# A change to a kernel

A Trainium2 kernel in raw Bass. Each change is traced through the code before it is run; then its result is given, and at the end why.

## The inputs

The reference program's inputs, by name, type and shape:

~~~text
L0_attn_x: float32 [8, 512, 128]
L0_ffn_weight: float32 [128, 128]
L1_attn_w_qkv: float32 [3072, 128]
L1_attn_w_out: float32 [128, 1024]
L1_attn_b_out: float32 [128]
L1_attn_ln_g: float32 [64]
L1_attn_ln_b: float32 [64]
L1_attn_w1: float32 [16, 64]
L1_attn_b1: float32 [16]
L1_attn_w2: float32 [1, 16]
L1_attn_b2: float32 [1]
L1_ffn_attn_norm_w: float32 [128]
L1_ffn_ffn_norm_w: float32 [128]
L1_ffn_wq: float32 [128, 128]
L1_ffn_wk: float32 [32, 128]
L1_ffn_wv: float32 [32, 128]
L1_ffn_wo: float32 [128, 128]
L1_ffn_gate_w: float32 [8, 128]
L1_ffn_expert_w: float32 [8, 128, 128]
~~~

## The kernel

This version passes the check below. Parts that the changes do not touch are left out, as marked.

~~~python
import concourse.bass as bass
from concourse import mybir
from contextlib import ExitStack
FP32 = mybir.dt.float32
BF16 = mybir.dt.bfloat16
ALU = mybir.AluOpType
ACT = mybir.ActivationFunctionType
AX = mybir.AxisListType
B, S, D = 8, 512, 128
R = 4
SEG = 64
TILES = B * R
CT = 8
CHUNKS = TILES // CT
DH, HEADS = 64, 16
PROJ = 16
TOP_K = 32
NSEL = 2 * TOP_K + 2
LOWEST = -3e38
HD4, KV4, NE = 8, 4, 8
KVD = KV4 * HD4
VW = 32
QT = S // 128
# ... lines 24 to 26 left out
LEAD = 3
# ... lines 28 to 32 left out
class Phase:
    def __init__(self, nc, ctx, tag=""):
        self.nc, self.ctx, self.tag, self.all_sems = nc, ctx, tag, []
    def sb(self, name, shape, dt=FP32):
        return self.ctx.enter_context(self.nc.sbuf_tensor(self.tag + name, shape, dt))
    def ps(self, name, shape, dt=FP32):
        return self.ctx.enter_context(self.nc.psum_tensor(self.tag + name, shape, dt))
    def sem(self, name):
        self.all_sems.append(self.nc.alloc_semaphore(name=self.tag + name))
        return self.all_sems[-1]
# ... lines 43 to 45 left out
    def sems(self, names):
        return {n: self.sem(n) for n in names.split()}
def dilated_and_ternary_phase(nc, top, dram):
    with ExitStack() as ctx:
        ph = Phase(nc, ctx, "a_")
        sm = ph.sems(
            "s1_std s1_ostd s1_orstd s2_std s2_ostd s3_std s3_qstd s1_stats s1_mv s1_rstd s1_norm s1_n s1_nT_psum s1_nT s1_scores s1_E s1_sum s1_O s1_ostats s1_omv "
            "s1_sq s1_var s1_onorm s1_y s1_x "
            "s2_stats s2_mv s2_rstd s2_norm s2_n s2_nT_psum s2_nT s2_xh s2_absmax s2_scale s2_rscale s2_ratio s2_q "
            "s2_qT_psum s2_qT s2_O s2_ostats s2_omv s2_sq s2_var s2_ors s2_ors2 s2_onorm s2_y s2_x s2_rounded "
            "s3_stats s3_mv s3_rstd s3_norm s3_n s3_nT_psum s3_nT s3_qm s3_qstats s3_qmv s3_qrstd s3_qnorm s3_z "
# ... lines 57 to 61 left out
        x_in = [ph.sem(f"x_in{c}") for c in chunks]
        score_kept = ph.sem("score_kept")
# ... lines 64 to 86 left out
        PS = [ph.ps(f"PS{c}", [128, CT, D]) for c in chunks]
# ... lines 88 to 96 left out
        with nc.Block() as block:
            @block.sync
            def _(sp):
                for loads, sem in ((FIRST, "loaded_first"), (OTHERS, "loaded")):
                    for name, dst in loads:
                        sp.dma_start(dst[:], dram[name]).then_inc(sm[sem], 16)
                for c in chunks:
                    sp.wait_ge(sm["s3_score"], done[c])
                    sp.dma_start(dram["scores"][:, 2 * S * c:2 * S * c + 2 * S],
                                 score[c][:, :, :, :].rearrange("a b p r -> a (b p r)")).then_inc(score_kept, 16)
                sp.wait_ge(score_kept, 16 * CHUNKS)
            @block.vector
            def _(dve):
                def stats(src, c, k, s, width=D):
                    for t in range(CT):
                        last = nc.vector.bn_stats(st[c][:, t, :], src(t))
# ... lines 113 to 264 left out
            def _(act):
                def normalise(dst, src, c, k):
                    for t in range(CT):
                        last = nc.scalar.activation(dst(t), src(t), ACT.Identity, bias=nb[c][:, t:t + 1],
                                                    scale=rs[c][:, t:t + 1])
                    return last
                def deviation(s, src, c, ready, eps=True):
                    act.wait_ge(sm[ready], done[c])
                    nc.scalar.activation(std[c][:, :], src(c), ACT.Sqrt,
# ... lines 274 to 345 left out
            def _(pool):
# ... lines 347 to 356 left out
            def _(pe):
                def transposes(dst, src, ident, n=CT):
                    for t in range(n):
                        last = nc.tensor.transpose(dst(t), src(t), ident)
                    return last
                def mm(out, lhsT, rhs, start=True, stop=True):
                    return nc.tensor.matmul(out, lhsT, rhs, start=start, stop=stop)
# ... lines 364 to 371 left out
                for c in chunks:
                    pe.wait_ge(sm["s1_nT"], done[c])
                    for t in range(CT):
                        last = mm(PS[c][:, t, :], nT[c][:, t, :], nT[c][:, t, :])
                    last.then_inc(sm["s1_scores"], 1)
                for c in chunks:
                    pe.wait_ge(sm["s1_E"], done[c])
                    for t in range(CT):
                        last = mm(PS[c][:, t, :], expS[c][:, t, :], n[c][:, t, :])
# ... lines 381 to 385 left out
                for c in chunks:
                    pe.wait_ge(sm["s2_nT"], done[c])
                    for t in range(CT):
                        last = mm(PS[c][:, t, :], nT[c][:, t, :], top.hadamard[:, :])
# ... lines 390 to 395 left out
                for c in chunks:
                    pe.wait_ge(sm["s2_qT"], done[c])
                    for t in range(CT):
                        for j in range(3):
                            last = mm(PS[c][:, t, :], qT[c][:, t, :], top.ternT[:, j, :], j == 0, j == 2)
# ... lines 401 to 405 left out
                for c in chunks:
# ... lines 407 to 409 left out
                    for t in range(CT):
                        last = mm(PS[c][:, t, 0:DH], nT[c][:, t, :], top.w_qmeanT[:, :])
# ... lines 412 to 416 left out
                for c in chunks:
                    pe.wait_ge(sm["s3_H"], done[c])
                    for a in range(2):
                        last = mm(PS[c][0:PROJ, 4 * a:4 * a + 4, :], top.w1T[:, :], HT[c][:, S * a:S * a + S])
                    last.then_inc(sm["s3_pre"], 1)
                for c in chunks:
                    pe.wait_ge(sm["s3_hidden"], done[c])
                    for a in range(2):
                        last = mm(PS[c][0:1, 4 * a:4 * a + 4, :], top.w2T[:, :], u[c][:, S * a:S * a + S])
                    last.then_inc(sm["s3_score_psum"], 1)
        ph.close()
def gated_attention_phase(nc, top, dram):
    with ExitStack() as ctx:
        ph = Phase(nc, ctx, "b_")
        sm = ph.sems(
            "scores_in top8 replaced mask_row zeroed tok_psum tok mask_bf exp_gate gate_den gate rank_psum rank_sub "
            "rank rank_rows_psum rank_rows rank_wide selT plain sel gather_psum nonsel bars gathered "
            "qk_psum qk_out qk_out_a v_psum v_out c_psum c_out yuc_psum yu_copy yu dy "
            "dots_psum diag_d diag_a dmax dmax0 centred probs em dsum den rden probs_n blocks "
            "O_psum O_out Y_psum Y")
        NQ = TILES // 16
        SC = [ph.sb(f"SC{j}", [B, S]) for j in range(3)]
        top8 = ph.sb("top8", [B, 8])
        mask_row = ph.sb("mask_row", [B, S])
# ... lines 441 to 446 left out
        rank_rows = ph.sb("rank_rows", [B, S], BF16)
# ... lines 448 to 452 left out
        V = ph.sb("V", [128, NQ, HEADS * DH])
# ... lines 454 to 463 left out
        P0 = ph.ps("P0", [128, 4, 512])
        P1 = ph.ps("P1", [128, 4, 512])
# ... lines 466 to 468 left out
        with nc.Block() as block:
            @block.sync
            def _(sp):
                sp.dma_start(SC[0][:, :], dram["scores"].rearrange("a (b s) -> (a b) s", b=B))\
                    .then_inc(sm["scores_in"], 16)
            @block.gpsimd
            def _(pool):
# ... lines 476 to 479 left out
            def _(dve):
                dve.wait_ge(sm["scores_in"], 16)
                for t in range(TOP_K // 8):
                    src = SC[0] if t == 0 else SC[1 + (t - 1) % 2]
                    if t:
                        dve.wait_ge(sm["replaced"], t)
                    nc.vector.max(top8[:, :], src[:, :]).then_inc(sm["top8"], 1)
                    dve.wait_ge(sm["top8"], t + 1)
                    nc.vector.match_replace(SC[1 + t % 2][:, :], top8[:, :], src[:, :], LOWEST)\
# ... lines 489 to 531 left out
                nc.vector.tensor_scalar(means[:, 0, :], G[:, :, NSEL - 1], 1.0 / S, None, ALU.mult)
                nc.vector.tensor_scalar(means[:, 1, :], G[:, :, NSEL - 2], 1.0 / (S - TOP_K), None, ALU.mult)\
# ... lines 534 to 542 left out
                nc.vector.tensor_copy(V[:, :, :], P1[:, :, :].rearrange("p (Q a) n -> p Q (a n)", a=2))\
# ... lines 544 to 552 left out
                for Q in range(NQ):
                    dve.wait_ge(sm["dots_psum"], Q + 1)
                    dots = (P0, P1)[Q][:, :, :].rearrange("p a (h k) -> p (a h) k", k=128)
                    for j in range(2):
                        rows = slice(32 * j, 32 * j + 32)
                        last = nc.vector.tensor_copy(diag[Q][rows, :, :], dots[rows, :, rows])
# ... lines 559 to 568 left out
                for Q in range(NQ):
# ... lines 570 to 572 left out
                    nc.vector.scalar_tensor_tensor(out=dsum[Q][:, :], in0=em[Q][:, :], scalar=float(S - TOP_K),
# ... lines 574 to 582 left out
                    for j in range(4):
                        rows = slice(32 * j, 32 * j + 32)
                        last = nc.vector.transpose(PT[Q][rows, :, rows], diag[Q][rows, :, :])
# ... lines 586 to 594 left out
            def _(act):
# ... lines 596 to 598 left out
                nc.scalar.activation(QK[:, HALF:, :, :], P0[:, :, :].rearrange("p i (k t) -> p i k t", k=2), ACT.Copy)\
                    .then_inc(sm["qk_out_a"], 1)
                for Q in range(NQ):
                    act.wait_ge(sm["dots_psum"], Q + 1)
                    dots = (P0, P1)[Q][:, :, :].rearrange("p a (h k) -> p (a h) k", k=128)
                    for j in range(2, 4):
                        rows = slice(32 * j, 32 * j + 32)
                        last = nc.scalar.activation(diag[Q][rows, :, :], dots[rows, :, rows], ACT.Copy)
# ... lines 607 to 613 left out
            def _(pe):
                def mm(out, lhsT, rhs, start=True, stop=True):
                    return nc.tensor.matmul(out, lhsT, rhs, start=start, stop=stop)
                pe.wait_ge(sm["mask_row"], 1)
                for k, src in enumerate((SC[0], mask_row)):
                    by_r = src[:, :].rearrange("b (p r) -> b r p", r=R)
# ... lines 620 to 624 left out
                mm(P1[:, 0, 0:R * B], top.lower[:, :], mask_bf[:, :, :], True, False)
                for r in range(1, R):
                    for r2 in range(r):
                        last = mm(P1[:, 0, r * B:r * B + B], top.ones_bf[:, :], mask_bf[:, r2, :], False,
# ... lines 629 to 636 left out
                for b in range(B):
                    pe.wait_ge(sm["sel"], b + 1)
                    for r in range(R):
                        last = mm(P0[:, b // 4, 128 * (b % 4):128 * (b % 4) + NSEL], top.N3[:, R * b + r, :],
# ... lines 641 to 643 left out
                for Q in range(NQ):
                    last = mm(P1[:, 2 + Q, :], top.batch_rows_bf[:, Q, :], rank_rows[:, :])
# ... lines 646 to 648 left out
                for half in range(2):
                    for i in range(HALF):
                        for k in range(2):
                            w = k * HEADS * DH + (half * HALF + i) * 128
                            last = mm((P1, P0)[half][:, i, 256 * k:256 * k + 256], top.w_qkvT[:, w:w + 128],
# ... lines 654 to 656 left out
                for Q in range(NQ):
                    for a in range(2):
                        w = 2 * HEADS * DH + 512 * a
                        last = mm(P1[:, 2 * Q + a, :], gv[:, 4 * Q:4 * Q + 4, :], top.w_qkvT[:, w:w + 512])
                last.then_inc(sm["v_psum"], 1)
                pe.wait_ge(sm["qk_out_a"], 1)
                for i in range(HEADS // 2):
                    w = 2 * HEADS * DH + 128 * i
                    last = mm(P0[:, 0, 16 * i:16 * i + 16], top.w_qkvT[:, w:w + 128], means[:, :, :])
                last.then_inc(sm["c_psum"], 1)
                pe.wait_ge(sm["c_out"], 1)
                for k in range(2):
                    for i in range(HEADS // 2):
                        last = mm(P0[0:B, 1, D * k:D * k + D], mv_[:, i, B * k:B * k + B], top.w_outT[:, i, :],
                                  i == 0, i == HEADS // 2 - 1)
                last.then_inc(sm["yuc_psum"], 1)
                for Q in range(NQ):
# ... lines 674 to 678 left out
                    for h in range(HEADS):
                        rows = slice(DH * (h % 2), DH * (h % 2) + DH)
                        at = place(h)
                        last = mm(dots[:, at // 4, 128 * (at % 4):128 * (at % 4) + 128],
                                  QK[rows, h // 2, 0, 128 * Q:128 * Q + 128], QK[rows, h // 2, 1, 128 * Q:128 * Q + 128])
                    last.then_inc(sm["dots_psum"], 1)
                for Q in range(NQ):
# ... lines 686 to 688 left out
                    for h in range(HEADS):
                        rows = slice(DH * (h % 2), DH * (h % 2) + DH)
                        last = mm(P0[rows, h // 8, 128 * (h // 2 % 4):128 * (h // 2 % 4) + 128],
                                  V[:, Q, DH * h:DH * h + DH], PT[Q][:, place(h), :])
# ... lines 693 to 696 left out
                    for i in range(HEADS // 2):
                        mm(P0[:, 2, 0:D], OT[:, i, :], top.w_outT[:, i, :], i == 0, False)
                    mm(P0[:, 2, 0:D], top.batch_rows[:, Q, :], dY[:, :], False, True)
                    mm(P0[:, 2, D:2 * D], top.batch_rows[:, Q, :], yu[:, :]).then_inc(sm["Y_psum"], 1)
        ph.close()
def projection_phase(nc, top, dram):
    with ExitStack() as ctx:
        ph = Phase(nc, ctx, "c_")
        sm = ph.sems("y_psum y_stats y_mv y_std y_rstd y_norm y x stats mv var2 std rstd norm nb2 a n4 aT_psum aT "
                     "q_psum k_psum v_psum q1 k1 qr kr q2 k2 q3 k3 v_ready zeroed")
        stored = [ph.sem(f"stored{c}") for c in range(2)]
        two = range(2)
        a = [ph.sb(f"a{c}", [128, CT, D]) for c in two]
        y = [ph.sb(f"y{c}", [128, CT, D]) for c in two]
        aT = [ph.sb(f"aT{c}", [128, 2, S]) for c in two]
        Qp = [ph.sb(f"Qp{c}", [128, 3, 2, S], BF16) for c in two]
        Qr = [ph.sb(f"Qr{c}", [128, 2, S]) for c in two]
        Kp = [ph.sb(f"Kp{c}", [KVD, 3, 2, S], BF16) for c in two]
        Kr = [ph.sb(f"Kr{c}", [KVD, 2, S]) for c in two]
# ... lines 716 to 720 left out
        PA = [ph.ps(f"PA{c}", [128, CT, D]) for c in two]
        PB = [ph.ps(f"PB{c}", [128, CT, D]) for c in two]
        X, N4 = top.X, top.N4
        n_stored = [0, 0]
        with nc.Block() as block:
            @block.sync
            def _(sp):
                for k in range(CHUNKS):
                    c = k % 2
                    sp.wait_ge(sm["q3"], k + 1)
                    sp.wait_ge(sm["k3"], k + 1)
                    for b in two:
                        entry = 2 * k + b
                        for slot, n, qpart, kpart in PAIRS:
                            sp.dma_start(dram["q_store"](entry, slot, n), Qp[c][:, qpart:qpart + n, b, :])\
                                .then_inc(stored[c], 16)
                            sp.dma_start(dram["k_store"](entry, slot, n),
                                         Kp[c][:, kpart:kpart + 1, b, :].broadcast_to([KVD, n, S]))\
                                .then_inc(stored[c], 16)
                            n_stored[c] += 2
                for c in two:
                    sp.wait_ge(stored[c], 16 * n_stored[c])
            @block.gpsimd
            def _(pool):
                nc.gpsimd.memset(top.V4[:, :, :, HD4:VW], 0.0).then_inc(sm["zeroed"], 1)
                pool.wait_ge(sm["zeroed"], 1)
                nc.gpsimd.memset(top.V4[:, :, :, HD4:HD4 + 1], 1.0).then_inc(sm["zeroed"], 1)
                for k0 in range(0, CHUNKS, 2):
# ... lines 749 to 754 left out
                    for k in (k0, k0 + 1):
                        c = k % 2
                        for dst, src, s1, s2 in ((Kp, Kr, "k2", "k3"), (Qp, Qr, "q2", "q3")):
                            pool.wait_ge(sm[s1], k + 1)
                            nc.gpsimd.tensor_tensor(dst[c][:, 2, :, :], src[c][:, :, :], dst[c][:, 1, :, :],
                                                    ALU.subtract).then_inc(sm[s2], 1)
            @block.vector
            def _(dve):
                def stats(src, c, k, s):
                    for t in range(CT):
                        last = nc.vector.bn_stats(st[c][:, t, :], src(t))
# ... lines 766 to 803 left out
                def chunk_p(k):
# ... lines 805 to 814 left out
                    nc.vector.tensor_copy(top.V4[:, CT * k:CT * k + CT, :, 0:HD4],
                                          PB[c][:, 0:2, :].rearrange("p a (t g d) -> p (a t) g d", t=4, g=KV4))\
# ... lines 817 to 821 left out
            @block.scalar
            def _(act):
                for k0 in range(0, CHUNKS, 2):
                    for k in (k0, k0 + 1):
                        c = k % 2
                        act.wait_ge(sm["y_mv"], k + 1)
                        nc.scalar.activation(std[c][:, 0, :], mv[c][:, :, 1], ACT.Sqrt, bias=top.eps[:, :])\
                            .then_inc(sm["y_std"], 1)
                    for k in (k0, k0 + 1):
                        c = k % 2
                        act.wait_ge(sm["y_norm"], k + 1)
                        for t in range(CT):
                            last = nc.scalar.activation(y[c][:, t, :], PA[c][:, t, :], ACT.Identity,
                                                        bias=nb[c][:, 0, t:t + 1], scale=rs[c][:, 0, t:t + 1])
                        last.then_inc(sm["y"], 1)
                    for k in (k0, k0 + 1):
                        c = k % 2
                        act.wait_ge(sm["var2"], k + 1)
                        nc.scalar.activation(std[c][:, :, :], nb[c][:, :, :], ACT.Sqrt).then_inc(sm["std"], 1)
                        act.wait_ge(sm["norm"], k + 1)
                        for t in range(CT):
                            last = nc.scalar.activation(a[c][:, t, :], X[:, CT * k + t, :], ACT.Identity,
                                                        bias=nb[c][:, 1, t:t + 1], scale=rs[c][:, 1, t:t + 1])
                        last.then_inc(sm["a"], 1)
                    for k in (k0, k0 + 1):
                        c = k % 2
                        kp = PA[c][0:KVD, :, :].rearrange("p (b n) t -> p b (n t)", b=2)
                        qp = PB[c][:, :, :].rearrange("p (b n) t -> p b (n t)", b=2)
                        for part, rest, ps, s0, s1, sr, s2 in ((Kp, Kr, kp, "k_psum", "k1", "kr", "k2"),
                                                               (Qp, Qr, qp, "q_psum", "q1", "qr", "q2")):
                            act.wait_ge(sm[s0], k + 1)
                            if k >= 2:
                                act.wait_ge(stored[c], 16 * 12 * (k // 2))
                            nc.scalar.activation(part[c][:, 0, :, :], ps, ACT.Copy).then_inc(sm[s1], 1)
                        for part, rest, sr, s2 in ((Kp, Kr, "kr", "k2"), (Qp, Qr, "qr", "q2")):
                            act.wait_ge(sm[sr], k + 1)
                            nc.scalar.activation(part[c][:, 1, :, :], rest[c][:, :, :], ACT.Copy).then_inc(sm[s2], 1)
            @block.tensor
            def _(pe):
                def mm(out, lhsT, rhs, start=True, stop=True):
                    return nc.tensor.matmul(out, lhsT, rhs, start=start, stop=stop)
                for k0 in range(0, CHUNKS, 2):
                    for k in (k0, k0 + 1):
                        c = k % 2
                        if k >= 2:
                            pe.wait_ge(sm["kr"], k - 1)
                        for t in range(CT):
                            b, r = 2 * k + t // R, t % R
                            rows = slice(TOP_K * (b % 4), TOP_K * (b % 4) + TOP_K)
                            mm(PA[c][:, t, :], top.selT[b // 4][rows, 128 * r:128 * r + 128],
                               top.Y[b // 4][rows, :], True, False)
                            last = mm(PA[c][:, t, :], top.first_row[rows, :], top.yU[b // 4][rows, :], False, True)
                        last.then_inc(sm["y_psum"], 1)
                    for k in (k0, k0 + 1):
                        c = k % 2
                        pe.wait_ge(sm["a"], k + 1)
                        for t in range(CT):
                            last = nc.tensor.transpose(PA[c][:, t, :], a[c][:, t, :], top.ident[:, :])
                        last.then_inc(sm["aT_psum"], 1)
                    for k in (k0, k0 + 1):
                        c = k % 2
                        pe.wait_ge(sm["aT"], k + 1)
                        if k >= 2:
                            pe.wait_ge(sm["v_ready"], k - 1)
                        for b in range(2):
                            last = mm(PA[c][0:KVD, R * b:R * b + R, :], top.wk4T[:, :], aT[c][:, b, :])
                        last.then_inc(sm["k_psum"], 1)
                        for b in range(2):
                            last = mm(PB[c][:, R * b:R * b + R, :], top.wq4T[:, :], aT[c][:, b, :])
                        last.then_inc(sm["q_psum"], 1)
                    for k in (k0, k0 + 1):
                        c = k % 2
                        pe.wait_ge(sm["qr"], k + 1)
                        for t in range(CT):
                            last = mm(PB[c][:, t // 4, KVD * (t % 4):KVD * (t % 4) + KVD],
                                      aT[c][:, t // 4, 128 * (t % 4):128 * (t % 4) + 128], top.wv4T[:, :])
                        last.then_inc(sm["v_psum"], 1)
        ph.close()
def causal_attention_phase(nc, top, dram):
    with ExitStack() as ctx:
# ... lines 902 to 914 stand in the diff
        mT = [ph.sb(f"mT{c}", [3 * HEADS, S], BF16) for c in two]
        P = [ph.sb(f"P{k}", [128, 2, PAIRW]) for k in range(4)]
# ... lines 917 to 927 stand in the diff
        half = lambda a, n: slice(64 * a, 64 * a + n)
        ORDER = [8 * a + i for i in range(HEADS // 2) for a in two]
        P_AT = (0, 512, 896, 1152)
        def wait(eng, sem, value):
            if value > 0:
                eng.wait_ge(sem, value)
        def steps(step):
            for n in range(B):
                step(n, n // 2, n % 2, n < B - 1)
        def fills(pair):
            places = [2 * (pair + LEAD) + j for j in two]
            return [(1 + k // HEADS, k % HEADS, f) for f in range(3) for k in places]
        def others(n, m, c, ahead):
            return (n + 1, m + c, 1 - c) if ahead == 1 else (n + 2, m + 1, c)
        def fills_of(n, pair, unit):
            return [(ahead, k, f) for ahead, k, f in fills(pair)[2 * unit:2 * unit + 2] if n + ahead < B]
        def turn(pair, unit, at):
            g, off = divmod(3 * (pair - 2) + unit - 1 - at, 6)
            return None if off else (0 if g >= 0 else 1, g % NG)
        def turns(n, pair, unit, at):
            got = turn(pair, unit, at)
            if got is None or (got[0] == 0 and n == B) or (got[0] == 1 and n == 0):
                return []
            return [(n - got[0], got[1], got[0])]
# ... lines 952 to 958 stand in the diff
                def load_stack(b, c, u):
                    for a in two:
                        sp.dma_start(Qs[c][half(a, ROWS), 4 * u:4 * u + 4, :], dram["q_load"](b, 8 * a + 4 * u, 4))\
# ... lines 962 to 969 stand in the diff
                    sp.wait_ge(rows_stored[c], 16 * m + 16)
                    for a in two:
                        at = 64 * a + ROWS
                        sp.dma_start(Qs[c][at:at + 3, :, :], dram["m_load"](c, a))\
# ... lines 974 to 981 stand in the diff
                        max_rows(n + 1, m if c == 0 else m + 1, 1 - c)
                        if n + 2 < B:
                            sp.wait_ge(sm["ST"], n * NT + NT)
                            load_stack(n + 2, c, 1)
                sp.wait_ge(sm["ones"], 2)
# ... lines 987 to 993 stand in the diff
            def _(pool):
                def step(n, m, c, more):
                    for pair in range(HEADS // 2):
                        for unit in range(3):
                            pool.wait_ge(sm["P"], n * NT + 3 * pair + unit + 1)
                            for at in ((P_AT[0],), (P_AT[1],), P_AT[2:])[unit]:
                                view = P[pair % 4][:, :, at:at + 128]
                                last = nc.gpsimd.affine_select(out=view, in_=view, compare_op=ALU.is_ge, fill=0.0,
                                                               base=0, pattern=[[0, 2], [1, 128]],
                                                               channel_multiplier=-1)
                            last.then_inc(sm["masked"], 1)
                for c in two:
                    nc.gpsimd.memset(Ks[c][:, :, :], 1.0).then_inc(sm["ones"], 1)
                steps(step)
            @block.vector
            def _(dve):
                def maxima(n, c, some):
# ... lines 1011 to 1017 stand in the diff
                                out=out_[:, at:at + w], in0=src[:, at:at + w], in1=wide_mask[:, 512 - w:512],
                                scale=1.0, scalar=LOWEST, op0=ALU.add, op1=ALU.max,
                                accum_out=mx[c][:, q, h:h + 1])
                        last.then_inc(sm["S_max"], 1)
                def split(n, c):
                    dve.wait_ge(sm["S_max"], n * NS + NS)
                    nc.vector.tensor_scalar(m3[c][:, :, 0, :], mx[c][:, :, :], -1.0, None, ALU.mult)\
                        .then_inc(sm["part1"], 1)
                    dve.wait_ge(sm["part1"], n + 1)
                    nc.vector.scalar_tensor_tensor(out=rest[c][:, 0, :, :], in0=mx[c][:, :, :], scalar=-1.0,
                                                   in1=m3[c][:, :, 0, :], op0=ALU.mult, op1=ALU.subtract)\
                        .then_inc(sm["rest1"], 1)
                    dve.wait_ge(sm["rest1"], n + 1)
                    nc.vector.tensor_copy(m3[c][:, :, 1, :], rest[c][:, 0, :, :]).then_inc(sm["part2"], 1)
                    dve.wait_ge(sm["part2"], n + 1)
                    nc.vector.tensor_tensor(m3[c][:, :, 2, :], rest[c][:, 0, :, :], m3[c][:, :, 1, :], ALU.subtract)\
# ... lines 1034 to 1040 stand in the diff
                        at = HD4 * (2 * g + i)
                        last = nc.vector.tensor_tensor(
                            top.O4[:, bass.ds(n * QT, QT), :].rearrange("p q (a x) -> p q a x", a=2)
                            [:, :, :, at:at + HD4], o[:, :, i, :, 0:HD4],
                            rden[:, :, i, :].rearrange("p q (a o) -> p q a o", o=1)
                            .broadcast_to([128, QT, 2, HD4]), ALU.mult)
                    last.then_inc(sm["O_tok"], 1)
                def step(n, m, c, more):
                    for pair in range(HEADS // 2):
# ... lines 1050 to 1061 stand in the diff
                maxima(0, 0, everything)
                split(0, 0)
                maxima(1, 1, everything[:6 * LEAD])
                steps(step)
                for pair, unit in LAST_TURNS:
                    for b, g, _ in turns(B, pair, unit, 5):
                        divide(b, g)
            @block.scalar
# ... lines 1070 to 1077 stand in the diff
                    nc.scalar.activation(OT[g % 2][:, :], pO[:, :], ACT.Copy).then_inc(sm["O_sb"], 1)
                def step(n, m, c, more):
                    for pair in range(HEADS // 2):
                        for unit in range(3):
                            act.wait_ge(sm["ST"], n * NT + 3 * pair + unit + 1)
                            if unit == 0:
                                wait(act, sm["PV"], n * NG + pair // 2 - 1)
                            w = 512 if unit == 0 else 384
# ... lines 1086 to 1092 stand in the diff
                rows(0, 0)
                steps(step)
                for pair, unit in LAST_TURNS:
                    for b, g, _ in turns(B, pair, unit, 3):
                        evacuate(b, g)
            @block.tensor
            def _(pe):
                def mm(out, lhsT, rhs, start=True, stop=True):
                    return nc.tensor.matmul(out, lhsT, rhs, start=start, stop=stop)
                def first(n, m, c, some):
                    for k, f in some:
# ... lines 1104 to 1121 stand in the diff
                            last = mm(dst[:, j, at:at + w], Ks[c][half(j, WITH_MAX), pair // 4,
# ... lines 1123 to 1178 stand in the diff
        ph = Phase(nc, ctx, "e_")
        sm = ph.sems("oT_psum oT proj h sq rms rrms hT_psum hT logits best index diff ediff wden w1 w2 picks pick1 "
                     "comb0 comb0b comb scale exp_psum scaled_d scaled_a halved summed total stats mv std rstd y out "
                     "stored")
        chunks = range(CHUNKS)
        two = range(2)
        small = lambda name, *shape, dt=FP32: [ph.sb(f"{name}{c}", [128, *shape], dt) for c in chunks]
        oT = small("oT", 2, S)
        hT = oT
        h, moe = small("h", CT, D), small("moe", CT, D)
        sq, rms, rr, rs, std = (small(name, CT) for name in ("sq", "rms", "rr", "rs", "std"))
        best, logit, index = small("best", CT, 8), small("logit", CT, NE), small("index", CT, 8, dt=mybir.dt.uint32)
        indexf, pick, comb = small("indexf", CT, 2), small("pick", 2, CT, NE), small("comb", CT, NE)
        w = small("w", 4, CT)
        st, mv = small("st", CT, 6), small("mv", CT, 2)
        T = [ph.sb(f"T{k}", [128, NE, D]) for k in range(4)]
        PA = [ph.ps(f"PA{k}", [128, CT, D]) for k in two]
        PE_ = [ph.ps(f"PE{k}", [128, NE, D]) for k in two]
        X = [top.X[:, CT * c:CT * c + CT, :] for c in chunks]
        N4 = [top.N4[:, CT * c:CT * c + CT, :] for c in chunks]
        O4 = [top.O4[:, CT * c:CT * c + CT, :] for c in chunks]
        wide = lambda a, n: a.rearrange("p (t o) -> p t o", o=1).broadcast_to([128, a.shape[1], n])
        by_batch = lambda a: a.rearrange("p (b n) t -> p b (n t)", b=2)
        LAG = 2
        PE_STEPS = {-11: "attention_by_channel", -9: "project", -7: "h_by_channel", -5: "gate"}
        DVE_STEPS = {-8: "residual", -4: "choose", -2: "weigh", 11: "total", 13: "normalise"}
        ACT_STEPS = {-10: "attention_by_channel", -7: "mean_square", -6: "h_by_channel", -3: "exp_difference",
                     12: "deviation"}
        TURNS = range(-11, TILES + 6)
        def due(u, steps):
            return [(steps[u - CT * c], c) for c in chunks if u - CT * c in steps]
        with nc.Block() as block:
            @block.sync
            def _(sp):
                for c in chunks:
                    sp.wait_ge(sm["out"], c + 1)
                    sp.dma_start(out[:, CT * c:CT * c + CT, :], moe[c][:, :, :]).then_inc(sm["stored"], 16)
                sp.wait_ge(sm["stored"], 16 * CHUNKS)
            @block.gpsimd
            def _(pool):
                def finish(c):
                    pool.wait_ge(sm["y"], c + 1)
                    nc.gpsimd.tensor_tensor(moe[c][:, :, :], h[c][:, :, :], X[c][:, :, :], ALU.add)\
                        .then_inc(sm["out"], 1)
                for u in range(TILES):
                    pool.wait_ge(sm["scaled_a" if u % 2 else "scaled_d"], u // 2 + 1)
                    nc.gpsimd.tensor_tensor(T[u % 4][:, 0:NE // 2, :], T[u % 4][:, 0:NE // 2, :],
                                            T[u % 4][:, NE // 2:NE, :], ALU.add).then_inc(sm["halved"], 1)
                    if u > CT and u % CT == 7:
                        finish(u // CT - 1)
                finish(CHUNKS - 1)
            @block.vector
            def _(dve):
                def residual(c):
                    dve.wait_ge(sm["proj"], c + 1)
                    nc.vector.tensor_tensor(h[c][:, :, :], PA[c % 2][:, :, :], N4[c][:, :, :], ALU.add)\
                        .then_inc(sm["h"], 1)
                def choose(c):
                    dve.wait_ge(sm["rms"], c + 1)
                    nc.vector.reciprocal(rr[c][:, :], rms[c][:, :]).then_inc(sm["rrms"], 1)
                    dve.wait_ge(sm["rrms"], c + 1)
                    dve.wait_ge(sm["logits"], c + 1)
                    nc.vector.tensor_tensor(logit[c][:, :, :],
                                            PA[c % 2][:, 0, 0:CT * NE].rearrange("p (t e) -> p t e", e=NE),
                                            wide(rr[c][:, :], NE), ALU.mult).then_inc(sm["scale"], 1)
                    dve.wait_ge(sm["scale"], c + 1)
                    for t in range(CT):
                        last = nc.vector.max(best[c][:, t, :], logit[c][:, t, :])
                    last.then_inc(sm["best"], 1)
                    dve.wait_ge(sm["best"], c + 1)
                    nc.vector.tensor_tensor(w[c][:, 0, :], best[c][:, :, 1], best[c][:, :, 0], ALU.subtract)\
                        .then_inc(sm["diff"], 1)
                    for t in range(CT):
                        last = nc.vector.max_index(index[c][:, t, :], best[c][:, t, :], logit[c][:, t, :])
                    last.then_inc(sm["index"], 1)
                    dve.wait_ge(sm["index"], c + 1)
                    nc.vector.tensor_copy(indexf[c][:, :, :], index[c][:, :, 0:2]).then_inc(sm["picks"], 1)
                    dve.wait_ge(sm["picks"], c + 1)
                    for j in two:
                        last = nc.vector.tensor_tensor(
# ... lines 1259 to 1329 left out
            def _(act):
                def attention_by_channel(c):
                    act.wait_ge(sm["oT_psum"], c + 1)
                    nc.scalar.activation(oT[c][:, :, :], by_batch(PA[c % 2][:, :, :]), ACT.Copy).then_inc(sm["oT"], 1)
                def h_by_channel(c):
                    act.wait_ge(sm["hT_psum"], c + 1)
                    nc.scalar.activation(hT[c][:, :, :], by_batch(PA[c % 2][:, :, :]), ACT.Copy).then_inc(sm["hT"], 1)
# ... lines 1337 to 1352 left out
                for u in TURNS:
                    if 0 <= u < TILES and u % 2:
# ... lines 1355 to 1358 left out
                        for e in range(NE):
                            last = nc.scalar.activation(T[u % 4][:, e, :], PE_[1][:, e, :], ACT.Copy,
# ... lines 1361 to 1374 left out
            def _(pe):
                def mm(out_, lhsT, rhs, start=True, stop=True):
                    return nc.tensor.matmul(out_, lhsT, rhs, start=start, stop=stop)
# ... lines 1378 to 1383 left out
                def project(c):
                    pe.wait_ge(sm["oT"], c + 1)
                    for t in range(CT):
                        lhsT = oT[c][:, t // R, :].rearrange("d (p r) -> d r p", r=R)[:, t % R, :]
                        last = mm(PA[c % 2][:, t, :], lhsT, top.wo4T[:, :])
# ... lines 1389 to 1395 left out
                def gate(c):
                    pe.wait_ge(sm["hT"], c + 1)
                    for t in range(CT):
                        last = mm(PA[c % 2][:, 0, NE * t:NE * t + NE], tokens(c, t), top.gate_expT[:, 0:NE])
                    last.then_inc(sm["logits"], 1)
                for u in TURNS:
                    if 0 <= u < TILES:
                        if u >= 2:
                            pe.wait_ge(sm["scaled_a" if u % 2 else "scaled_d"], u // 2)
                        for a in two:
                            last = mm(PE_[u % 2][:, 4 * a:4 * a + 4, :], tokens(u // CT, u % CT),
# ... lines 1407 to 1418 left out
def sandwich(nc, dram, out):
    with ExitStack() as ctx:
        top = Phase(nc, ctx)
        top.X = top.sb("X", [128, TILES, D])
        top.N3 = top.sb("N3", [128, TILES, D])
        top.N4 = top.N3
        top.V4 = top.sb("V4", [128, TILES, KV4, VW])
        top.O4 = top.sb("O4", [128, TILES, D])
        top.ident = top.sb("ident", [128, 128])
        top.ident_bf = top.sb("ident_bf", [128, 128], BF16)
        top.eps = top.sb("eps", [128, 1])
        top.eps_rms = top.sb("eps_rms", [128, 1])
        top.hadamard = top.sb("hadamard", [128, D])
        top.ternT = top.sb("ternT", [128, 3, D], BF16)
        top.w_qmeanT = top.sb("w_qmeanT", [128, DH])
        top.ln_gb = top.sb("ln_gb", [DH, 2])
        top.w1T = top.sb("w1T", [DH, PROJ])
        top.b1 = top.sb("b1", [PROJ, 1])
        top.w2T = top.sb("w2T", [PROJ, 1])
        top.b2 = top.sb("b2", [1, 1])
        top.w_qkvT = top.sb("w_qkvT", [128, 3 * HEADS * DH])
        top.w_outT = top.sb("w_outT", [128, HEADS // 2, D])
        top.b_out = top.sb("b_out", [B, D])
        top.iota = top.sb("iota", [128, TOP_K + 1])
        top.iota_col = top.sb("iota_col", [128, 1])
        top.batch_rows = top.sb("batch_rows", [B, 2, 128])
        top.batch_rows_bf = top.sb("batch_rows_bf", [B, 2, 128], BF16)
        top.first_row = top.sb("first_row", [128, 128])
        top.lower_f = top.sb("lower_f", [128, 128])
        top.lower = top.sb("lower", [128, 128], BF16)
        top.ones_bf = top.sb("ones_bf", [128, 128], BF16)
        top.selT = [top.sb(f"selT{Q}", [128, S]) for Q in range(2)]
        top.Y = [top.sb(f"Y{Q}", [128, D]) for Q in range(2)]
        top.yU = [top.sb(f"yU{Q}", [128, D]) for Q in range(2)]
        top.qkv4T = top.sb("qkv4T", [128, D + 2 * KVD])
        top.wq4T, top.wk4T, top.wv4T = (top.qkv4T[:, 0:D], top.qkv4T[:, D:D + KVD], top.qkv4T[:, D + KVD:D + 2 * KVD])
        top.wo4T = top.sb("wo4T", [128, D])
        top.gate_expT = top.sb("gate_expT", [128, NE + NE * D])
        top.norm_w = top.sb("norm_w", [128, 2])
        top.mask_f = top.sb("mask_f", [128, 128])
        top.mask_bf = top.sb("mask_bf", [128, 128], BF16)
# ... lines 1460 to 1464 left out
def kernel(**inputs):
# ... lines 1466 to 1505 left out
    dram["scores"] = nc.dram_tensor("scores", (1, B * S), FP32, kind="Internal").ap()
    q_stack = nc.dram_tensor("q_stack", (B, SLOTS, HD4, HEADS, S), BF16, kind="Internal").ap()
    k_stack = nc.dram_tensor("k_stack", (B, SLOTS, HD4, KV4, S), BF16, kind="Internal").ap()
    m_rows = nc.dram_tensor("m_rows", (2, 3, 2, HEADS // 2, S), BF16, kind="Internal").ap()
    def stack_load(stack):
        return lambda b, head, n: stack[bass.ds(b, 1), :, :, head:head + n, :].rearrange("o j d h t -> (o j d) h t")
# ... lines 1512 to 1520 left out
    return got.reshape(128, B, R, D).transpose(1, 0, 2, 3).reshape(B, S, D)
~~~

## The check

Each version is built for the chip and then run in the instruction-level simulator with its race detector on. The run must end, and the outputs must be finite and agree with the reference within bounds. A version can fail by a data race, a semaphore race, a deadlock, NaN or inf, wrong values, a read of memory that it has not written, or a refusal by the build. The simulator fills memory that was never written with NaN and refuses most reads of bytes that still belong to an earlier tile. The race detector takes semaphore waits and drains, with what follows from them, as order. Queue order serves between TensorE's matmuls and transposes, except in the row-tile case below; on another engine it does not order a compute instruction's write after an earlier compute instruction's read, whatever the distance. It also counts as data races, when nothing orders them, two engines on one PSUM bank and 32-partition quadrant, reads included; two matmuls from different row tiles of one tiling mode into one bank and quadrant; and two Pool instructions in which different Q7 cores both read or both write the same 16 partitions, the cores being counted from each operand's start partition. A wait on an engine's compute instruction covers its earlier compute instructions. Most reads of SBUF or PSUM bytes last written under another tensor's name are refused, padding included.

## Change 1, to the kernel above

~~~diff
--- before.py
+++ after.py
@@ -902,13 +902,14 @@
         ph = Phase(nc, ctx, "d_")
         sm = ph.sems("mask_wide ones S S_max part1 rest1 part2 rest2 parts mT_psum mT ST P masked PV O_sb O_T rden O_tok")
         two = range(2)
+        RING = 3
+        SPLIT_AT = HEADS // 2 - LEAD
+        ROWS_UNIT = 3 * SPLIT_AT + 2
         stacks = [[ph.sem(f"stacks{c}{a}") for a in two] for c in two]
-        v_in = [ph.sem(f"v_in{c}") for c in two]
         rows_stored = [ph.sem(f"rows_stored{c}") for c in two]
         rows_in = [ph.sem(f"rows_in{c}") for c in two]
         Qs = [ph.sb(f"Qs{c}", [128, HEADS // 2, S], BF16) for c in two]
         Ks = [ph.sb(f"Ks{c}", [128, KV4 // 2, S], BF16) for c in two]
-        V = [ph.sb(f"V{c}", [128, QT, KV4, VW]) for c in two]
         mx = [ph.sb(f"mx{c}", [128, QT, HEADS]) for c in two]
         rest = [ph.sb(f"rest{c}", [128, 2, QT, HEADS]) for c in two]
         m3 = [ph.sb(f"m3{c}", [128, QT, 3, HEADS], BF16) for c in two]
@@ -917,11 +918,11 @@
         OT = [ph.sb(f"OT{k}", [128, S]) for k in two]
         rden = ph.sb("rden", [128, QT, 2, 2])
         wide_mask = ph.sb("wide_mask", [128, 512], BF16)
-        masked_S = [ph.sb(f"masked_S{k}", [128, 512], BF16) for k in two]
-        pS = [ph.ps(f"pS{k}", [128, 512]) for k in two]
+        masked_S = [ph.sb(f"masked_S{k}", [128, 512], BF16) for k in range(RING)]
+        pS = [ph.ps(f"pS{k}", [128, 512]) for k in range(RING)]
         pT = [ph.ps(f"pT{k}", [128, 2, 512]) for k in two]
         pO = ph.ps("pO", [128, S])
-        pM = ph.ps("pM", [128, S])
+        pM = [pT[ROWS_UNIT % 2][0:3 * HEADS, j, S - 128:S].bitcast(BF16) for j in two]
         NS, NT, NG = 3 * HEADS, 3 * HEADS // 2, KV4
         ROWS = SLOTS * HD4
         WITH_MAX = ROWS + 3
@@ -952,7 +953,6 @@
         LAST_TURNS = [(u // 3, u % 3) for u in range(7)]
         everything = [(k + j, f) for k in range(0, HEADS, 2) for f in range(3) for j in two]
         fill_of = lambda k, f: 6 * (k // 2) + 2 * f + k % 2
-        SPLIT_AT = HEADS // 2 - LEAD
         with nc.Block() as block:
             @block.sync
             def _(sp):
@@ -962,8 +962,6 @@
                             .then_inc(stacks[c][u], 16)
                         sp.dma_start(Ks[c][half(a, ROWS), u:u + 1, :], dram["k_load"](b, 2 * a + u, 1))\
                             .then_inc(stacks[c][u], 16)
-                def load_v(b, c):
-                    sp.dma_start(V[c][:, :, :, :], top.V4[:, bass.ds(b * QT, QT), :, :]).then_inc(v_in[c], 16)
                 def max_rows(n, m, c):
                     sp.wait_ge(sm["mT"], n + 1)
                     sp.dma_start(dram["m_store"](c), mT[c][:, :]).then_inc(rows_stored[c], 16)
@@ -974,8 +972,6 @@
                             .then_inc(rows_in[c], 16)
                 def step(n, m, c, more):
                     if more:
-                        wait(sp, sm["PV"], n * NG)
-                        load_v(n + 1, 1 - c)
                         if n + 2 < B:
                             sp.wait_ge(sm["ST"], n * NT + NT // 2)
                             load_stack(n + 2, c, 0)
@@ -987,7 +983,6 @@
                 for b in two:
                     for u in two:
                         load_stack(b, b, u)
-                load_v(0, 0)
                 max_rows(0, 0, 0)
                 steps(step)
             @block.gpsimd
@@ -1011,7 +1006,7 @@
                     for k, f in some:
                         h, fill = ORDER[k], fill_of(k, f)
                         dve.wait_ge(sm["S"], n * NS + fill + 1)
-                        src, out_ = pS[fill % 2], masked_S[fill % 2]
+                        src, out_ = pS[fill % RING], masked_S[fill % RING]
                         for q, at in ((3, 0),) if f == 0 else ((2, 0),) if f == 1 else ((1, 0), (0, 256)):
                             w = 128 * q + 128
                             last = nc.vector.tensor_tensor_reduce(
@@ -1034,7 +1029,7 @@
                         .then_inc(sm["parts"], 1)
                 def divide(n, g):
                     dve.wait_ge(sm["O_T"], n * NG + g + 1)
-                    o = pM[:, :].rearrange("p (q i a d) -> p q i a d", q=QT, i=2, a=2)
+                    o = pO[:, :].rearrange("p (q i a d) -> p q i a d", q=QT, i=2, a=2)
                     nc.vector.reciprocal(rden[:, :, :, :], o[:, :, :, :, HD4]).then_inc(sm["rden"], 1)
                     dve.wait_ge(sm["rden"], n * NG + g + 1)
                     for i in two:
@@ -1050,12 +1045,12 @@
                         if more and pair == SPLIT_AT:
                             split(n + 1, 1 - c)
                         for unit in range(3):
+                            for b, g, _ in turns(n, pair, unit, 5):
+                                divide(b, g)
                             if more:
                                 for ahead, k, f in fills_of(n, pair, unit):
                                     b, _, b_c = others(n, m, c, ahead)
                                     maxima(b, b_c, [(k, f)])
-                            for b, g, _ in turns(n, pair, unit, 5):
-                                divide(b, g)
                 nc.vector.memset(wide_mask[:, 0:384], 0.0)
                 nc.vector.tensor_copy(wide_mask[:, 384:512], top.mask_bf[:, :]).then_inc(sm["mask_wide"], 1)
                 dve.wait_ge(sm["mask_wide"], 1)
@@ -1070,8 +1065,9 @@
             def _(act):
                 def rows(n, c):
                     act.wait_ge(sm["mT_psum"], n + 1)
-                    nc.scalar.activation(mT[c][:, :], pM[0:3 * HEADS, 0:S // 2].bitcast(BF16), ACT.Copy)\
-                        .then_inc(sm["mT"], 1)
+                    for j in two:
+                        last = nc.scalar.activation(mT[c][:, 256 * j:256 * j + 256], pM[j], ACT.Copy)
+                    last.then_inc(sm["mT"], 1)
                 def evacuate(n, g):
                     act.wait_ge(sm["PV"], n * NG + g + 1)
                     wait(act, sm["O_T"], n * NG + g - 1)
@@ -1086,7 +1082,7 @@
                             nc.scalar.activation(P[pair % 4][:, :, P_AT[unit]:P_AT[unit] + w],
                                                  pT[(3 * pair + unit) % 2][:, :, 0:w], ACT.Exp,
                                                  scale=float(HD4) ** -0.5).then_inc(sm["P"], 1)
-                            if more and pair == SPLIT_AT and unit == 1:
+                            if more and 3 * pair + unit == ROWS_UNIT:
                                 rows(n + 1, 1 - c)
                             for b, g, _ in turns(n, pair, unit, 3):
                                 evacuate(b, g)
@@ -1104,18 +1100,22 @@
                         h, i, a, fill = ORDER[k], ORDER[k] % 8, k % 2, fill_of(k, f)
                         if k % 8 == 0 and f == 0:
                             pe.wait_ge(stacks[c][k // 8], 64 * m + 64)
-                        wait(pe, sm["S_max"], n * NS + fill - 1)
-                        dst = pS[fill % 2]
+                        wait(pe, sm["S_max"], n * NS + fill - RING + 1)
+                        dst = pS[fill % RING]
                         for q, at in ((3, 0),) if f == 0 else ((2, 0),) if f == 1 else ((1, 0), (0, 256)):
                             w = 128 * q + 128
                             last = mm(dst[:, at:at + w], Qs[c][half(a, ROWS), i, 128 * q:128 * q + 128],
                                       Ks[c][half(a, ROWS), h // 4 % 2, 0:w])
                         last.then_inc(sm["S"], 1)
-                def second(n, m, c, pair, unit):
+                def second(n, m, c, pair, unit, more):
                     if pair == 0 and unit == 0:
                         pe.wait_ge(rows_in[c], 32 * m + 32)
                     wait(pe, sm["P"], n * NT + 3 * pair + unit - 1)
+                    if more and 3 * pair + unit == ROWS_UNIT + 2:
+                        pe.wait_ge(sm["mT"], n + 2)
                     dst = pT[(3 * pair + unit) % 2]
+                    if more and 3 * pair + unit == ROWS_UNIT:
+                        rows(n + 1, 1 - c)
                     for kt, at in ((0, 0),) if unit == 0 else ((1, 0),) if unit == 1 else ((2, 0), (3, 256)):
                         w = S - 128 * kt
                         for j in two:
@@ -1123,56 +1123,48 @@
                                                                   128 * kt:128 * kt + 128],
                                       Qs[c][half(j, WITH_MAX), pair, 128 * kt:S])
                     last.then_inc(sm["ST"], 1)
-                def values(n, m, c, g, kt):
+                def values(n, g, kt):
                     if kt == 0:
-                        if g == 0:
-                            pe.wait_ge(v_in[c], 16 * m + 16)
                         pe.wait_ge(sm["masked"], n * NT + 6 * g + 6)
-                        wait(pe, sm["O_sb"], n * NG + g)
+                        wait(pe, sm["O_tok"], n * NG + g)
                     w = S - 128 * kt
                     for j in range(4):
-                        last = mm(pO[32 * j:32 * j + 32, 128 * kt:S], V[c][:, kt, 2 * (j % 2) + g // 2, :],
+                        last = mm(pO[32 * j:32 * j + 32, 128 * kt:S], top.V4[:, n * QT + kt, 2 * (j % 2) + g // 2, :],
                                   P[(2 * g + j // 2) % 4][:, j % 2, P_AT[kt]:P_AT[kt] + w], kt == 0, kt == QT - 1)
                     if kt == QT - 1:
                         last.then_inc(sm["PV"], 1)
-                def outputs(n, m, c, pair, unit, more):
+                def outputs(n, m, c, pair, unit):
                     for kt in range(QT):
-                        for b, g, back in turns(n, pair, unit, kt):
-                            values(b, m + c - 1 if back else m, 1 - c if back else c, g, kt)
-                    for b, g, _ in turns(n, pair, unit, 5):
-                        by_token(b, g, more)
-                def by_token(n, g, more=False):
+                        for b, g, _ in turns(n, pair, unit, kt):
+                            values(b, g, kt)
+                    for b, g, _ in turns(n, pair, unit, 4):
+                        by_token(b, g)
+                def by_token(n, g):
                     pe.wait_ge(sm["O_sb"], n * NG + g + 1)
-                    wait(pe, sm["O_tok"], n * NG + g)
-                    if more and g == 1:
-                        pe.wait_ge(sm["mT"], n + 2)
                     for q in range(QT):
-                        last = nc.tensor.transpose(pM[:, 128 * q:128 * q + 128],
+                        last = nc.tensor.transpose(pO[:, 128 * q:128 * q + 128],
                                                    OT[g % 2][:, 128 * q:128 * q + 128], top.ident[:, :])
                     last.then_inc(sm["O_T"], 1)
                 def rows(n, c):
-                    wait(pe, sm["O_tok"], (n - 1) * NG + 1)
                     pe.wait_ge(sm["parts"], n + 1)
                     for q in range(QT):
-                        last = nc.tensor.transpose(pM[0:3 * HEADS, 64 * q:64 * q + 64].bitcast(BF16),
+                        last = nc.tensor.transpose(pM[q // 2][:, 128 * (q % 2):128 * (q % 2) + 128],
                                                    m3[c][:, q, :, :].rearrange("p k h -> p (k h)"), top.ident_bf[:, :])
                     last.then_inc(sm["mT_psum"], 1)
                 def step(n, m, c, more):
                     for pair in range(HEADS // 2):
                         for unit in range(3):
-                            second(n, m, c, pair, unit)
+                            second(n, m, c, pair, unit, more)
                             if more:
                                 for ahead, k, f in fills_of(n, pair, unit):
                                     first(*others(n, m, c, ahead), [(k, f)])
-                                if pair == SPLIT_AT and unit == 1:
-                                    rows(n + 1, 1 - c)
-                            outputs(n, m, c, pair, unit, more)
+                            outputs(n, m, c, pair, unit)
                 first(0, 0, 0, everything)
                 rows(0, 0)
                 first(1, 0, 1, everything[:6 * LEAD])
                 steps(step)
                 for pair, unit in LAST_TURNS:
-                    outputs(B, B // 2, 0, pair, unit, False)
+                    outputs(B, B // 2, 0, pair, unit)
         ph.close()
 def experts_phase(nc, top, dram, out):
     with ExitStack() as ctx:
~~~

### Trace

1. Hunks in order.
 - Names: `RING = 3`, `SPLIT_AT` moved, `ROWS_UNIT`; `v_in` and the `V` buffers go.
 - `masked_S` and `pS` become rings of three; `pM` becomes two bf16 views inside `pT`.
 - Sync queue: `load_v` and `wait(sp, sm["PV"], n * NG)` go.
 - DVE: ring index in `maxima`, `divide` reads `pO`, and divides run before maxima.
 - ACT: `rows` becomes two copies at `ROWS_UNIT`.
 - PE: `first` waits by RING; `second` calls `rows` and waits on `mT`; `values` reads `top.V4` and waits on `O_tok`; `by_token` moves from turn 5 to 4 and writes `pO`.

2. Constants and space. SPLIT_AT = 8 − 3 = 5 and ROWS_UNIT = 17, so `pM` lies in `pT[1]`. PSUM banks: pS 3, pT 4, pO 1, in all 8 of 8. SBUF loses two V buffers (4·4·32·4 = 2 KiB each) and gains 1 KiB. Each `pM[j]` is `[48, 128]` fp32, which becomes `[48, 256]` bf16. Two transposes fill each view at columns 0 and 128, and `mT[c][:, 256 * j:256 * j + 256]` keeps the order q = 0..3. Nothing is left unfilled.

3. Do the transposes keep legal PSUM writes? They write bf16 from bf16, 128 elements at unit step from a word boundary. The Trainium skill's PSUM page says that a 2-byte transpose then places each element at its own address, overwrites, and clears the bank's bits. Later matmuls in `second` use the default start=True, so they overwrite their own columns and clear only bits, not data. The transposed bytes in columns 384:512 survive.

4. Does unit 17 itself cover columns 384:512? Pair 5 unit 2 writes kt = 2 at 0:256 and kt = 3 at 256:384, and ACT reads `0:w` with w = 384. Disjoint. Before that, unit 15 (pair 5 unit 0) wrote all 512 columns of `pT[1]`; `wait(pe, sm["P"], n * NT + 3 * pair + unit - 1)` asks n·24+16, which is exp of unit 15 done. PE reaches `rows` only after that wait.

5. Can PE write `pT[1]` while ACT `rows` reads it? ACT runs exp 17, then `rows(n+1)`, waiting `mT_psum` n+2. PE's unit 18 goes to `pT[0]`. Unit 19 is next on `pT[1]`, and there `pe.wait_ge(sm["mT"], n + 2)` holds: rows(0) gives 1 and rows(n+1) gives n+2. Both copies are covered, since the increment sits on the later. For rows(0,0), PE's unit 0 waits `rows_in[0]` at 32, behind the stores waiting on `mT`, so units 0 and 1 follow the read. Closed.

6. Row tiles in `pT[1]`: transposes contract 128 partitions and output 48; `second` contracts from partitions 0 or 64 in a smaller tiling mode, with j choosing the bank. The conflict rule concerns different row tiles of one mode. The modes differ here, so no conflict arises between these.

7. Row tiles in `pS`. fill = 6·(k//2)+2f+k%2, so a = k%2 equals fill parity. With two banks each bank had one row tile; with three, fill 0 (a=0) and fill 3 (a=1) share `pS[0]`. Is there more than queue order between them? Fill 3 waits S_max ≥ n·48+3−2 = n·48+1, meaning `maxima` of fill 0 finished, and that waited S ≥ n·48+1 from fill 0's matmul. The semaphore chain orders them. A middle trip: fill 20 waits 18+1 = fill 17 done, n·48+18 = 20−2. It matches.

8. Ring across batches: 48 % 3 = 0, so fill 0 of the next batch uses `pS[0]` after fill 45, waiting for n·48−2, which is 46 of the previous 48 complete. Fill 45 is the 46th. The issue order is consecutive: `everything` and `fills` both run f outside j inside each pair, and k = 16 at pair 5 starts batch n+2 at fill 0. `masked_S` of fill−3 is complete before S of the present fill through the same chain.

9. `pO` timetable, with u = 3·pair+unit: `turn` gives u − 7 − at. Values of g = 0 run at u = 7, 8, 9, 10; evacuate follows exp 10; `by_token` at 11; divide at 12; values of g = 1 begin at 13. For g = 3 values run at u = 1..4 of the next batch, by_token 5, divide 6. LAST_TURNS covers u = 0..6.

10. Hazards on `pO`. The evacuation reads it; `by_token` waits O_sb n·4+g+1 before overwriting. `divide` waits O_T. The next values wait `O_tok` n·4+g, the number of finished divides. Since each divide follows O_T, which follows O_sb, dropping the direct O_sb wait loses nothing. No transpose falls between kt = 0 and kt = 3 of a group, so bits stay set during accumulation.

11. `rden` is one buffer, and `by_token` lost `wait(pe, sm["O_tok"], n * NG + g)`. Could the next reciprocal overwrite it under an earlier read? values(g) on PE already waited O_tok for g, and by_token(g) follows through PV and O_sb to O_T, which DVE awaits. The order survives. `OT[g % 2]` keeps its O_T wait at n·4+g−1.

12. Removed `load_v`: `top.V4[:, n * QT + kt, ...]` names the same tile that the copy took, at most 7·4+3 = 31, fp32 on both sides. It was written in `projection_phase` under that name, by Pool and DVE, in a previous Block. The old DMA also read it in this Block, the first time (`load_v(0, 0)`) without a wait here on DVE's copies. The Block's closing code is not printed. PE's ordering rests on the Block boundary covering every engine; in addition PE here waits on `stacks`, loaded by DMA on the sync queue after that phase's `stored` waits.

13. That last chain checked further: the sync queue there waited q3 and k3, not directly `v_ready`. For k = 2, 3 PE waits v_ready k−1, and for k = 3 it also waits qr 4, which follows chunk 2's copy on DVE, so only the last chunk's V4 copy depends on the boundary. It is first read at batch 6. DVE's own phase-d instructions follow that copy on its queue, and PE waits on `S_max` from DVE, a wait that covers earlier ones. Pool's zero and one columns are similarly covered by `masked`. So order holds even without the boundary.

14. Did the removed PV wait protect another DMA? In step 6 there is no ST wait, but `max_rows(7)` waits mT ≥ 8. That follows PE `rows(7)`, after batch 5's `rows_in[1]` wait and its `second` reads of `Qs[1]`. m_store, `Qs` rows and `mT` are ordered. Other `load_stack` calls keep their ST waits.

15. Deadlock? PE u=17 waits parts n+2; DVE's split at u=15 needs fills through u=14, all issued by PE. PE u=13 waits O_tok; DVE divide at u=12 comes before its maxima and needs by_token at u=11, whose O_sb needs PV of u=10. PE u=19 waits mT, which needs exp 17 and the transposes of u=17. In the tail, values at u=1 wait O_tok 31, given by divide(7,2) at u=0 after O_T 31 from u=23. No cycle.

16. Forecast: no fault found. The riskiest access is the alternation of row tiles in the three `pS` banks, closed by `wait(pe, sm["S_max"], n * NS + fill - RING + 1)`; the borrowed corner of `pT[1]` comes next, closed by the `mT` wait at unit 19. A pass is expected, with a residue for the mixed tiling modes of step 6.

Verdict before the run: it passes the check (chance of passing: 86 in 100).

### Result

The version passed the check. It also gave the right result on a Trainium2 chip.

## Why change 1 passed

A near version failed with a data race:

~~~text
RaceCondition: Single-core race (core 0)
WRITE(d_masked_S0) without proper synchronization with prior op WRITE(d_masked_S0) which is DVE instruction #795, but this WRITE is only synchronized with DVE instructions through #794.
[cut]
~~~

From that version to this one:

~~~diff
--- before.py
+++ after.py
@@ -919,5 +919,5 @@
         rden = ph.sb("rden", [128, QT, 2, 2])
         wide_mask = ph.sb("wide_mask", [128, 512], BF16)
-        masked_S = [ph.sb(f"masked_S{k}", [128, 512], BF16) for k in two]
+        masked_S = [ph.sb(f"masked_S{k}", [128, 512], BF16) for k in range(RING)]
         pS = [ph.ps(f"pS{k}", [128, 512]) for k in range(RING)]
         pT = [ph.ps(f"pT{k}", [128, 2, 512]) for k in two]
@@ -1007,5 +1007,5 @@
                         h, fill = ORDER[k], fill_of(k, f)
                         dve.wait_ge(sm["S"], n * NS + fill + 1)
-                        src, out_ = pS[fill % RING], masked_S[fill % 2]
+                        src, out_ = pS[fill % RING], masked_S[fill % RING]
                         for q, at in ((3, 0),) if f == 0 else ((2, 0),) if f == 1 else ((1, 0), (0, 256)):
                             w = 128 * q + 128
~~~

The easiest break is the rewrite of `masked_S` scratch on DVE. The skip distance comes from PE: `wait(pe, sm["S_max"], n * NS + fill - RING + 1)` lets fill f start once fills up to f−3 have finished on DVE. DVE then waits only `dve.wait_ge(sm["S"], n * NS + fill + 1)`, so that chain proves fill f−3 complete and no later one. `masked_S[fill % RING]` has fill f−3 as its previous writer, which is what the chain covers.

The near version kept two buffers, `masked_S[fill % 2]`, beside the ring of three `pS`. Its previous writer was f−2. The message shows a WRITE of `d_masked_S0` ordered through DVE #794 against a prior WRITE, #795. The pair is likely fill 2 after fill 0, where the PE wait value is 0 and is skipped.

The deciding rule comes from the check and the message: DVE queue order alone does not order these two writes. In the earlier kernel two buffers sufficed, because `fill - 1` made fill f−2 complete. Batch ends hold too, since 48 is a multiple of 3.

The printed lines only write `masked_S`, so harm on a chip from the near version is doubtful; no chip run of it is shown.

The trace in hindsight. The forecast was right. Step 8 decided the real risk: "masked_S of fill−3 is complete before S of the present fill through the same chain". Step 7 did the same for `pS`. No step's conclusion is false, but the "18+1" that step 7 gives for fill 20 is a slip: the wait value is n·48+18, that is 17+1, as the same sentence goes on to say. Step 16 ranked the `pS` row tiles as riskiest, while the near version broke in `masked_S`, whose protection is the same wait. Steps 12 and 13 lean in part on the Block's closing code and the `v_ready` increment, both left out. The pass settles the doubt in step 6 about mixed tiling modes in `pT[1]` for the checker; the chip run gave the right result.

To carry over. When a ring of PSUM buffers is deepened and its wait loosened, check every other buffer indexed by the same counter, write-only scratch included: its previous writer must be no later than the fill that the loosened wait proves complete, unless another wait or an explicit drain covers that writer.
